# A change to a kernel

A Trainium2 kernel in raw Bass. Each change is traced through the code before it is run; then its result is given, and at the end why.

## The kernel

This version passes the check below. Parts that the changes do not touch are left out, as marked.

~~~python
from collections import namedtuple
from contextlib import ExitStack
import numpy as np
import concourse.bass as bass
from concourse import mybir
F32 = mybir.dt.float32
ACT = mybir.ActivationFunctionType
ALU = mybir.AluOpType
AX = mybir.AxisListType
I32 = mybir.dt.int32
B, CH, IMG, P = 16, 3, 128, 16
D, F, NH = 192, 768, 12
NI, NT = (IMG // P) ** 2, 32
N = NI + NT
GS = 4
NG = B // GS
HC = 96
TA, TB = GS * NI, GS * N
HD, HD2 = D // NH, 64
DI, KC = 2 * D, 4
TILES_A, TILES_B = TA // 128, TB // 128
KP = CH * P * P // 128
EXPERTS = NH - 2
# ... lines 24 to 27 left out
DVE_LESS = 8
FIRST_K = {"b_u": 1}
V96 = {"tok_g": 0, "tok_ff2_b": 2, "ln1_g": 4, "ln1_b": 6, "ln2_g": 8, "ln2_b": 10, "ln3_g": 12, "ln3_b": 14,
       "tok_b": 16, "n": 18}
A_H_ORDER = (0, 2, 4, 1, 3, 5)
A_PARTS = ((128, slice(0, 8)), (64, slice(8, 12)))
PAIR_AT = {0: (0, 0), 1: (1, 0), 2: (2, 0), 4: (0, 1), 5: (1, 1), 3: (2, 1)}
# ... lines 35 to 74 stand in the diff
    order, placed = [], {}
    for word in text.split():
        word, _, bank = word.partition("=")
        word, _, group = word.partition(":")
# ... lines 79 to 112 left out
for twin, chain in TWIN.items():
# ... lines 114 to 156 left out
    "b_qT": 2, "b_kB": 4, "b_mid": 3, "proj_b": 1, "tproj_b": 1, "bias_cols": 1,
    "b_vB": 1, "b_sub": 9, "b_exp": 6, "b_pT": 3, "b_w": 9, "b_oT": 4, "x2_tm": 3,
    "hx": 2, "b_h": 2, "h2_tm": 3,
}
# ... lines 161 to 167 stand in the diff
for name_ in BANKS:
    if name_ not in ("warm",) and name_[0] not in TWIN:
        of_chain = PER_A if name_[0] == "a" and name_ not in ONCE else PER_C if name_[0] == "c" else PER_B
        of_chain[filled(name_)] = len({unit[1] for unit in ORDER if unit[0] == name_})
PER_GROUP = {**PER_A, **PER_B, **PER_C, **{"early_" + n_: k for n_, k in PER_A.items()},
             **{"late_" + n_: k for n_, k in PER_C.items()}}
TO_SP = (filled("a_em"), filled("a_ht"))
LATEST = ("x1_tm", "x_u", "x_stats", "x_root", filled("a_out"))
# ... lines 176 to 180 left out
    before = SHARED[name]
# ... lines 182 to 187 left out
def program(nc, xT, txtT, patchT, ident, peT, mask, prio, vec96, vec128, patch_b, tok_ff1, tok_ff2, tok_qkv, tok_proj,
            in_proj, out_proj, qkv, attn_proj, ffn1, ffn2, ffn2_b, cqkv, cproj, cproj_b, cgate, out):
    ctx = ExitStack()
    with ctx:
# ... lines 192 to 217 left out
        ones_row = sb("ones_row", [128, 2])
# ... lines 219 to 234 left out
        w_cgate = sb("w_cgate", [128, 2, EXPERTS + 4])
# ... lines 236 to 269 left out
        bT = sb("bT", [128, 2, TB])
        side_c = sb("side_c", [128, 2 * TB + TILES_B * D])
        cT, out_rows = cut(side_c, (2, TB), (TILES_B, D))
        xlT = sb("xlT", [128, 2, TB])
        u2 = sb("u2", [128, TILES_B, D])
        n0, n1 = DI // 128 * GS * (N + KC - 1), DI // 128 * TB
        xpad = attn[:, 0:n0].rearrange("p (c s t) -> p c s t", c=DI // 128, s=GS)
        cv = attn[:, n0:n0 + n1].rearrange("p (c s t) -> p c s t", c=DI // 128, s=GS)
        sz = attn[:, n0 + n1:n0 + 2 * n1].rearrange("p (c t) -> p c t", c=DI // 128)
# ... lines 279 to 284 stand in the diff
        b_oT = heads[0:HC + 1, 2 * TB:4 * TB].rearrange("p (c t) -> p c t", c=2)
        b_vB_all = heads[:, 4 * TB:].rearrange("p (s h d) -> p s h d", s=GS, h=NH)
        c_v_all = heads[:, 0:2 * NH * HD2].rearrange("p (b h d) -> p b h d", b=2, h=NH)
        b_vB, c_v = b_vB_all[0:N], c_v_all[0:N]
        b_kB = sb("b_kB", [128, 2 * 2 * 6 * N])
        b_kBv = b_kB[:, 0:2 * 2 * TB].rearrange("p (o c t) -> p o c t", o=2, c=2)
        w_parity = sb("w_parity", [128, 2])
        c_oT = b_kB[:, :].rearrange("p (c t) -> p c t", c=NH * HD2 // 128)
        pr_all = sb("pr", [128, 2, NH * N])
        pr = pr_all[0:N]
        pT_all = sb("pT", [128, NH, N])
        pT = pT_all[0:N]
# ... lines 297 to 304 left out
        c_qT, = cut(side_q, (NH // 2, TB))
        b_h = c_oT
        last_row = b_kB
        c_kT, = cut(side_k, (NH // 2, TB))
# ... lines 309 to 312 left out
        ss = sb("ss", [128, 2 * NH])
# ... lines 314 to 324 left out
        e_xr, e_u = cut(pT_all.rearrange("p h t -> p (h t)"), (TILES_B, D), (TILES_B, D))
# ... lines 326 to 345 left out
        S = {}
# ... lines 347 to 360 left out
        s_ones = sem("ones_row")
# ... lines 362 to 380 left out
            def upto(self, name, group, k=None):
                return upto(self.own(name), group, k)
# ... lines 383 to 386 left out
        def upto(name, group, k=None):
            return base(name) + group * PER_GROUP[name] + (PER_GROUP[name] if k is None else k)
        def slot(w, unit):
            first = PLACES.bank[w.unit(unit)]
            if BANKS[unit[0]] == 1:
                return psum_all[:, first, :]
            return psum_all[:, first:first + BANKS[unit[0]], :]
        waited = {}
        def reads_before(w, unit, *own):
            most = {w.own(name): upto(w.own(name), w.count(unit), k) for name, k in own}
            for name, k, group in sorted(PLACES.over[w.unit(unit)], key=ORDER.index, reverse=True):
                for read, n in READ_BY[name](k):
                    before = 0 if name in ONCE else done_before(name[0], group)
                    most[read] = max(most.get(read, 0), upto(read, before, n))
            new = {name: value for name, value in most.items() if value > waited.get(S[name].name, 0)}
            for name, value in new.items():
                waited[S[name].name] = value
            return [(S[name], value) for name, value in new.items()]
        def fill_count(w, unit):
            return w.upto(filled(unit[0]), w.count(unit), unit[1] + 1 - FIRST_K.get(unit[0], 0))
        def fill_sem(w, unit):
            return w.S[filled(unit[0])]
        def run(eng, steps):
            views, seen_warm = {}, False
            for name, k, group in ORDER:
                if plain(name) not in steps:
                    continue
                single = name in ONCE or name in ("warm",)
                chain, of = ("a", 1) if single else (name[0], group)
                first = (chain, of) in (("d", 0), ("a", 1), ("b", 0), ("c", 0))
                if name == "warm":
                    first, seen_warm = not seen_warm, True
                if (chain, of, first) not in views:
                    views[chain, of, first] = Where(chain, of, first)
# ... lines 421 to 426 stand in the diff
            return v_bias[0:rows, VB[name] + c:VB[name] + c + 1]
        def col128(name, c=0):
            return v128[:, V128[name] + c:V128[name] + c + 1]
        block = ctx.enter_context(nc.Block())
        def lapped_rows(eng, name, dst, src, rows=HC, cols=None):
            cols = cols or ((slice(0, src.shape[2]), slice(0, src.shape[2])),)
            for dst_rows, part, src_rows, from_part in ((slice(0, HC), 0, slice(0, HC), 0),
                                                        (slice(HC, 128), 0, slice(0, 128 - HC), 1),
                                                        (slice(0, HC - 64), 1, slice(64, HC), 0),
                                                        (slice(HC - 64, HC - 64 + rows), 1, slice(0, rows), 1)):
                for to, at in cols:
                    eng.dma_start(dst[dst_rows, part, to], src[src_rows, from_part, at]).then_inc(loads[name], 16)
        def split_rows(eng, name, dst, src, cols):
            for dst_rows, part, src_rows in ((slice(0, HC), 0, slice(0, HC)),
# ... lines 441 to 444 left out
                for to, at in cols:
                    eng.dma_start(dst[dst_rows, part, to], src[src_rows, from_part, at]).then_inc(loads[name], 16)
# ... lines 447 to 449 left out
        def bias_row(eng, at, src, rows=1):
            n = src.shape[0] // rows
            eng.dma_start(bias_rows[at:at + rows, 0:n], src.rearrange("(c p) -> c p", p=n)).then_inc(loads["cols"], 16)
# ... lines 453 to 466 left out
        def _(sp):
# ... lines 468 to 499 left out
            def a_em(w, _):
# ... lines 501 to 505 left out
            def a_ht(w, _):
# ... lines 507 to 517 left out
        def _(pe):
# ... lines 519 to 523 left out
            def split_product(outs, lhs, rhs, last, narrow_first, halves=(0, 1, 0), banks=None, lapped=True):
                banks = banks or list(range(len(outs)))
                for narrow in ((1, 0) if narrow_first else (0, 1)):
                    opens, closes = narrow == int(narrow_first), narrow != int(narrow_first)
                    for n, out_ap in enumerate(outs):
                        r = slice(halves[n] * 64, halves[n] * 64 + 64) if narrow else slice(0, 128)
                        kc = (halves[n] if narrow else 1 - halves[n]) if lapped else narrow
                        m = pe.matmul(out_ap, lhs(n, kc, r), rhs(n, kc, r), start=opens and banks[n] not in banks[:n],
                                      stop=closes and banks[n] not in banks[n + 1:])
                m.then_inc(last, 1)
# ... lines 534 to 569 left out
            def narrow_first(w, unit):
                return w.unit(unit) in NARROW_FIRST
# ... lines 572 to 596 left out
                for sem_read, value in reads_before(w, ("a_bc", 0)):
# ... lines 598 to 602 left out
                  .then_inc(fill_sem(w, ("a_bc", 0)), 1)
            def a_em(w, _):
                pe.wait_ge(w.S["x_in"], w.upto("x_in", w.a))
                for sem_read, value in reads_before(w, ("a_em", 0)):
# ... lines 607 to 614 left out
                m.then_inc(fill_sem(w, ("a_em", 0)), 1)
            def a_x0(w, _):
                pe.wait_ge(w.S["a_xn"], w.upto("a_xn", w.a))
                for sem_read, value in reads_before(w, ("a_x0", 0)):
# ... lines 619 to 624 left out
                m.then_inc(fill_sem(w, ("a_x0", 0)), 1)
# ... lines 626 to 628 left out
                for sem_read, value in reads_before(w, ("a_f1", j)):
# ... lines 630 to 641 left out
                            fill_sem(w, ("a_f1", j)), narrow_first(w, ("a_f1", j)))
            def a_f2(w, j):
                for sem_read, value in reads_before(w, ("a_f2", j), ("a_h", 6 * j + 1)):
# ... lines 645 to 653 left out
                m.then_inc(fill_sem(w, ("a_f2", j)), 1)
            def a_h2(w, j):
                for sem_read, value in reads_before(w, ("a_h2", j), ("a_h", 6 * j + 1)):
# ... lines 657 to 666 left out
                m.then_inc(fill_sem(w, ("a_h2", j)), 1)
            def a_qk(w, _):
                pe.wait_ge(w.S["x1T"], w.upto("x1T", w.a))
                for sem_read, value in reads_before(w, ("a_qk", 0)):
# ... lines 671 to 676 left out
                              lambda n, kc, r: w.x.x1T[r, kc, :], fill_sem(w, ("a_qk", 0)), narrow_first(w, ("a_qk", 0)), banks=[0, 1, 0],
# ... lines 678 to 680 left out
                for sem_read, value in reads_before(w, ("a_v", 0)):
# ... lines 682 to 694 left out
                m.then_inc(fill_sem(w, ("a_v", 0)), 1)
# ... lines 696 to 698 left out
                for sem_read, value in reads_before(w, ("a_s", t2)):
# ... lines 700 to 707 left out
                m.then_inc(fill_sem(w, ("a_s", t2)), 1)
            def a_pt(w, t2):
                pe.wait_ge(w.S["a_exp"], w.upto("a_exp", w.a, t2 + 1))
                for sem_read, value in reads_before(w, ("a_pt", t2)):
# ... lines 712 to 716 left out
                m.then_inc(fill_sem(w, ("a_pt", t2)), 1)
# ... lines 718 to 720 left out
                for sem_read, value in reads_before(w, ("a_o", t2)):
# ... lines 722 to 729 left out
                m.then_inc(fill_sem(w, ("a_o", t2)), 1)
            def a_ot(w, t2):
                pe.wait_ge(w.S["a_on"], w.upto("a_on", w.a, 2 * t2 + 2))
                for sem_read, value in reads_before(w, ("a_ot", t2)):
# ... lines 734 to 737 left out
                m.then_inc(fill_sem(w, ("a_ot", t2)), 1)
            def a_pr(w, _):
                pe.wait_ge(w.S["a_oT"], w.upto("a_oT", w.a))
                for sem_read, value in reads_before(w, ("a_pr", 0)):
# ... lines 742 to 749 left out
                           lambda kc, k: w.x.a_oT[0:k, kc, :], fill_sem(w, ("a_pr", 0)) if c else None)
# ... lines 751 to 753 left out
                for sem_read, value in reads_before(w, ("a_ht", 0)):
# ... lines 755 to 760 left out
                m.then_inc(fill_sem(w, ("a_ht", 0)), 1)
# ... lines 762 to 766 left out
                        for sem_read, value in reads_before(w, ("a_u", 0)):
                            pe.wait_ge(sem_read, value)
                    m = turned(t, tile, w.x.u)
                m.then_inc(fill_sem(w, ("a_u", 0)), 1)
# ... lines 771 to 781 left out
                        for sem_read, value in reads_before(w, ("b_u", n)):
                            pe.wait_ge(sem_read, value)
                    m = turned(t, tile, w.x.u if n == 1 else u2)
                m.then_inc(fill_sem(w, ("b_u", n)), 1)
            def c_u(w, _):
                pe.wait_ge(w.S["ln_u"], w.upto("ln_u", w.group))
                for sem_read, value in reads_before(w, ("c_u", 0)):
# ... lines 789 to 792 left out
                m.then_inc(fill_sem(w, ("c_u", 0)), 1)
            def a_in(w, j):
                pe.wait_ge(w.S["x_lnT"], w.upto("x_lnT", w.a, 2))
                for sem_read, value in reads_before(w, ("a_in", j)):
# ... lines 797 to 802 left out
                            lambda c, kc, r: xlT[r, kc, :], fill_sem(w, ("a_in", j)), narrow_first(w, ("a_in", j)))
# ... lines 804 to 812 left out
            def a_out(w, tile):
                pe.wait_ge(w.S["gate"], w.upto("gate", w.a))
                for sem_read, value in reads_before(w, ("a_out", tile)):
# ... lines 816 to 818 left out
                tm_product(w, ("a_out", tile), w.x.cv.rearrange("p c s t -> p c (s t)"), w_out, DI // 128)
            def b_qk(w, _):
                pe.wait_ge(w.S["lnT"], w.upto("lnT", w.b, 2))
                for sem_read, value in reads_before(w, ("b_qk", 0)):
# ... lines 823 to 827 left out
                            lambda c, kc, r: bT[r, kc, :], fill_sem(w, ("b_qk", 0)), narrow_first(w, ("b_qk", 0)))
            def b_v(w, _):
                pe.wait_ge(w.S["lnT"], w.upto("lnT", w.b, 2))
                for sem_read, value in reads_before(w, ("b_v", 0)):
# ... lines 832 to 837 left out
                              lambda s, kc, r: w_qkv[r, kc, 2 * D:3 * D], fill_sem(w, ("b_v", 0)), narrow_first(w, ("b_v", 0)), (0, 1, 0, 1),
                              [0, 1, 0, 1])
            def b_s(w, s):
                pe.wait_ge(w.S["b_kB"], w.upto("b_kB", w.b))
                pe.wait_ge(w.S["b_qT"], w.upto("b_qT", w.b))
                for sem_read, value in reads_before(w, ("b_s", s)):
                    pe.wait_ge(sem_read, value)
                t = slot(w, ("b_s", s))
                for pair in (0, 1, 2, 4, 5, 3):
# ... lines 847 to 850 left out
                    for of in range(GS):
                        at = of * N + s * 32
# ... lines 853 to 856 left out
                m.then_inc(fill_sem(w, ("b_s", s)), 1)
# ... lines 858 to 863 left out
            def b_pt(w, s):
                pe.wait_ge(w.S["b_w"], w.upto("b_w", w.b, 3 * s + 3))
                for sem_read, value in reads_before(w, ("b_pt", s)):
# ... lines 867 to 871 left out
                m.then_inc(fill_sem(w, ("b_pt", s)), 1)
            def b_o(w, s):
                for sem_read, value in reads_before(w, ("b_o", s), ("b_pT", 3), ("b_vB", 1)):
                    pe.wait_ge(sem_read, value)
                t = slot(w, ("b_o", s))
                for h in range(NH):
                    c, row = h // 6, h % 6 // 2 * 2 * HD
                    at = PAIR_AT[h // 2][0] * 4 + PAIR_AT[h // 2][1] * 2 + h % 2
                    m = pe.matmul(t[row:row + 2 * HD, c * N:(c + 1) * N], b_vB_all[:, s, h, :], b_pT[:, at, s, :],
                                  start=(h % 2 == 0), stop=(h % 2 == 1))
                m.then_inc(fill_sem(w, ("b_o", s)), 1)
            def samples_of(tile):
                return -(-(tile + 1) * 128 // N)
            def b_pr(w, tile):
                for sem_read, value in reads_before(w, ("b_pr", tile), ("b_oT", samples_of(tile))):
                    pe.wait_ge(sem_read, value)
                t = slot(w, ("b_pr", tile))
# ... lines 889 to 892 left out
                chunks(t[:, 0:D], lambda kc, k: b_oT[0:k, kc, tile * 128:(tile + 1) * 128],
                       lambda kc, k: w_proj[0:k, kc, :], fill_sem(w, ("b_pr", tile)))
            def b_f1(w, j):
                pe.wait_ge(w.S["lnT"], w.upto("lnT", w.b, 4))
                for sem_read, value in reads_before(w, ("b_f1", j)):
# ... lines 898 to 901 left out
                three_banks([t[:, c, 0:TB] for c in range(3)],
                            lambda c, kc, r: w_ff1[r, kc, (3 * j + c) * 128:(3 * j + c + 1) * 128],
                            lambda c, kc, r: bT[r, kc, :], fill_sem(w, ("b_f1", j)), narrow_first(w, ("b_f1", j)))
            def b_f2(w, tile):
                pe.wait_ge(w.S["b_h"], w.upto("b_h", w.b, 1))
                for sem_read, value in reads_before(w, ("b_f2", tile)):
# ... lines 908 to 910 left out
                tm_product(w, ("b_f2", tile), b_h, w_ff2, F // 128, halves="b_h")
            def c_g(w, _):
                pe.wait_ge(w.S["c_T"], w.upto("c_T", w.c))
                for sem_read, value in reads_before(w, ("c_g", 0)):
                    pe.wait_ge(sem_read, value)
                t = slot(w, ("c_g", 0))
# ... lines 917 to 923 stand in the diff
                for sem_read, value in reads_before(w, ("c_qk", tile)):
                    pe.wait_ge(sem_read, value)
                t = slot(w, ("c_qk", tile))
                gated_weights(w)
                three_banks([t[:, n, :] for n in range(3)],
                            lambda n, kc, r: w.y.cT[r, kc, tile * 128:(tile + 1) * 128],
                            lambda n, kc, r: w_cqkv[r, kc, n * 512:(n + 1) * 512], fill_sem(w, ("c_qk", tile)),
                            narrow_first(w, ("c_qk", tile)))
            def c_qt(w, tile):
                pe.wait_ge(w.S["qkn"], w.upto("qkn", w.c, tile + 1))
                pe.wait_ge(w.S["qk_root"], w.upto("qk_root", w.c, (tile + 1) * (ROOT_STEPS + 1)))
                for sem_read, value in reads_before(w, ("c_qt", tile)):
                    pe.wait_ge(sem_read, value)
                t = slot(w, ("c_qt", tile))
# ... lines 938 to 940 left out
                m.then_inc(fill_sem(w, ("c_qt", tile)), 1)
            def c_v_(w, s):
                pe.wait_ge(w.S["c_T"], w.upto("c_T", w.c))
                for sem_read, value in reads_before(w, ("c_v", s)):
                    pe.wait_ge(sem_read, value)
# ... lines 946 to 956 stand in the diff
                    for odd in (1, 0):
# ... lines 958 to 965 stand in the diff
            def c_pt(w, s):
                pe.wait_ge(w.S["c_w"], w.upto("c_w", w.c, 4 * s + 4))
                for sem_read, value in reads_before(w, ("c_pt", s)):
# ... lines 969 to 983 stand in the diff
                for sem_read, value in reads_before(w, ("c_pr", tile), ("c_oT", samples_of(tile))):
                    pe.wait_ge(sem_read, value)
                if w.first:
                    pe.wait_ge(loads["cproj"], 16 * n_loads["cproj"])
                tm_product(w, ("c_pr", tile), w.y.c_oT, w_cproj, NH * HD2 // 128)
            def warm(w, k):
                for sem_read, value in reads_before(w, ("warm", k)):
                    pe.wait_ge(sem_read, value)
                t = slot(w, ("warm", k))
# ... lines 993 to 1003 left out
        def _(act):
            for part in range(3):
                j = slice(2 * part, 2 * part + 2)
                act.dma_start(e_x_in[:, j, :], xT[0, :, j]).then_inc(loads[f"patch{part}"], 16)
# ... lines 1008 to 1017 left out
            def a_f1(w, j):
                act.wait_ge(fill_sem(w, ("a_f1", j)), fill_count(w, ("a_f1", j)))
# ... lines 1020 to 1022 left out
                for c in A_H_ORDER:
                    act.activation(w.x.a_h[:, c, :], t[:, c // 2, c % 2 * TA:(c % 2 + 1) * TA], ACT.Gelu_apprx_tanh,
                                   bias=bias_col("tok_ff1", c)).then_inc(w.S["a_h"], 1)
            def a_qk(w, _):
                act.wait_ge(fill_sem(w, ("a_qk", 0)), fill_count(w, ("a_qk", 0)))
# ... lines 1028 to 1036 left out
            def a_v(w, _):
                act.wait_ge(fill_sem(w, ("a_v", 0)), fill_count(w, ("a_v", 0)))
# ... lines 1039 to 1044 left out
            def a_e(w, t2):
                act.wait_ge(w.S["a_sub"], w.upto("a_sub", w.a, 2 * t2 + 2))
                act.activation(w.x.a_p[:, t2, :], w.x.a_p[:, t2, :], ACT.Exp, scale=HD ** -0.5).then_inc(w.S["a_exp"], 1)
            def a_pt(w, t2):
                act.wait_ge(fill_sem(w, ("a_pt", t2)), fill_count(w, ("a_pt", t2)))
# ... lines 1050 to 1052 left out
            def a_ot(w, t2):
                act.wait_ge(fill_sem(w, ("a_ot", t2)), fill_count(w, ("a_ot", t2)))
# ... lines 1055 to 1058 left out
            def a_ht(w, _):
                act.wait_ge(w.S["x_stats"], w.upto("x_stats", w.a, TILES_B))
                act.wait_ge(fill_sem(w, ("a_ht", 0)), fill_count(w, ("a_ht", 0)))
# ... lines 1062 to 1066 left out
            def a_u(w, _):
                act.wait_ge(fill_sem(w, ("a_u", 0)), fill_count(w, ("a_u", 0)))
                t = slot(w, ("a_u", 0))
                act.activation(xlT[:, 0, :], t[:, 0, 0:TB], ACT.Identity, scale=split_col("ln1_g", 0),
                               bias=split_col("ln1_b", 0)).then_inc(w.S["x_lnT"], 1)
            def b_u(w, n):
                act.wait_ge(fill_sem(w, ("b_u", n)), fill_count(w, ("b_u", n)))
                t = slot(w, ("b_u", n))
                act.activation(bT[:, 0, :], t[:, 0, 0:TB], ACT.Identity, scale=split_col(f"ln{n + 1}_g", 0),
# ... lines 1076 to 1082 stand in the diff
                if j == 0:
                    for c in range(3):
                        m = act.activation(w.x.xpad[:, c, :, KC - 1:], t[:, c, 0:TB].rearrange("p (s t) -> p s t", s=GS),
                                           ACT.Copy)
                    m.then_inc(w.S["in_rows"], 1)
                    return
                act.activation(w.x.sz, t[:, :, 0:TB], ACT.Silu).then_inc(w.S["in_rows"], 1)
            def a_cv(w, c):
                act.wait_ge(w.S["conv"], w.upto("conv", w.a, (c + 1) * KC))
                act.activation(w.x.cv[:, c], w.x.cv[:, c], ACT.Silu).then_inc(w.S["conv_act"], 1)
            def b_qk(w, _):
                act.wait_ge(s_set, 6)
                act.wait_ge(fill_sem(w, ("b_qk", 0)), fill_count(w, ("b_qk", 0)))
# ... lines 1096 to 1098 left out
                act.activation(b_qT[:, 0, :], t[:, 0, 0:TB], ACT.Identity, bias=bias_col("q")).then_inc(w.S["b_qT"], 1)
                act.activation(b_qT[0:64, 1, :], t[0:64, 1, 0:TB], ACT.Identity, bias=bias_col("q", 1, 64))\
                   .then_inc(w.S["b_qT"], 1)
                for odd in range(2):
                    act.activation(b_kBv[:, odd, 0, :], t[:, 2, 0:TB], ACT.Identity, scale=w_parity[:, odd:odd + 1],
                                   bias=k_bias[:, odd, 0:1]).then_inc(w.S["b_kB"], 1)
                    act.activation(b_kBv[0:64, odd, 1, :], t[64:128, 1, 0:TB], ACT.Identity,
                                   scale=w_parity[0:64, odd:odd + 1], bias=k_bias[0:64, odd, 1:2])\
                       .then_inc(w.S["b_kB"], 1)
            def b_v(w, _):
                act.wait_ge(fill_sem(w, ("b_v", 0)), fill_count(w, ("b_v", 0)))
# ... lines 1110 to 1116 left out
            def numerators(w, stage, s, head):
# ... lines 1118 to 1120 left out
                for h in range(DVE_LESS, NH):
                    m = act.activation(e[:, s % 2, h * N:(h + 1) * N], t[0:rows, h // 4, h % 4 * N:(h % 4 + 1) * N], ACT.Exp,
                                       scale=head ** -0.5, bias=less[0:rows, s % 2, h - DVE_LESS:h - DVE_LESS + 1])
                m.then_inc(w.S[stage + "_exp"], 1)
                act.wait_ge(w.S[stage + "_sub"], w.upto(stage + "_sub", w.count(stage), 3 * s + 3))
                part = e[:, s % 2, 0:DVE_LESS * N]
                act.activation(part, part, ACT.Exp, scale=head ** -0.5).then_inc(w.S[stage + "_exp"], 1)
            def b_pt(w, s):
                act.wait_ge(fill_sem(w, ("b_pt", s)), fill_count(w, ("b_pt", s)))
# ... lines 1130 to 1137 left out
            def b_o(w, s):
                act.wait_ge(fill_sem(w, ("b_o", s)), fill_count(w, ("b_o", s)))
                t = slot(w, ("b_o", s))
                act.activation(b_oT[0:HC, :, s * N:(s + 1) * N], t[0:HC, 0:2 * N].rearrange("p (c t) -> p c t", c=2),
                               ACT.Copy).then_inc(w.S["b_oT"], 1)
            def b_f1(w, j):
                act.wait_ge(fill_sem(w, ("b_f1", j)), fill_count(w, ("b_f1", j)))
# ... lines 1145 to 1148 left out
            def c_g(w, _):
                act.wait_ge(w.S["g_step"], w.upto("g_step", w.c, 4))
                act.activation(gsm[:, 1], gsm[:, 1], ACT.Exp).then_inc(w.S["g_exp"], 1)
            def c_qk(w, tile):
                act.wait_ge(fill_sem(w, ("c_qk", tile)), fill_count(w, ("c_qk", tile)))
                t = slot(w, ("c_qk", tile))
                if tile > 0:
                    act.wait_ge(w.S["ss"], w.upto("ss", w.c, tile))
                if tile == 1 and w.chain == "c" and w.group < 2:
                    act.wait_ge(w.S[filled("a_em")], w.upto(filled("a_em"), w.a))
                act.activation(sq.rearrange("p (b n) -> p b n", b=3), t[:, :, :], ACT.Square).then_inc(w.S["sq"], 1)
                if tile == 2:
                    act.wait_ge(fill_sem(w, ("c_qt", 0)), fill_count(w, ("c_qt", 0)))
                act.activation(qkn[tile % 2].rearrange("p (b n) -> p b n", b=3), t[:, :, :], ACT.Copy)\
                   .then_inc(w.S["qk_raw"], 1)
            def c_qt(w, tile):
                if w.first:
                    act.wait_ge(loads["tables"], 16 * n_loads["tables"])
                act.wait_ge(fill_sem(w, ("c_qt", tile)), fill_count(w, ("c_qt", tile)))
                t = slot(w, ("c_qt", tile))
                tv = t[:, :, :].rearrange("p b (n t) -> p (b n) t", t=128)
                cols = slice(tile * 128, (tile + 1) * 128)
                act.activation(w.y.c_qT[:, :, cols], tv[:, 0:6, :], ACT.Identity, scale=col128("q_w"), bias=col128("q_b"))
                act.activation(w.y.c_kT[:, :, cols], tv[:, 6:12, :], ACT.Identity, scale=col128("k_w"),
                               bias=col128("k_b")).then_inc(w.S["c_qkT"], 1)
            def c_v_(w, s):
                act.wait_ge(fill_sem(w, ("c_v", s)), fill_count(w, ("c_v", s)))
# ... lines 1176 to 1184 stand in the diff
                t = slot(w, ("c_o", s))
                act.activation(w.y.c_oT[:, :, s * N:(s + 1) * N].rearrange("p (b n) t -> p b n t", b=2),
                               t[:, :, 0:3 * N].rearrange("p b (n t) -> p b n t", t=N), ACT.Copy)\
                   .then_inc(w.S["c_oT"], 1)
            def c_pr(w, tile):
                if tile == TILES_B - 1:
                    act.wait_ge(w.S["out_tm"], w.upto("out_tm", w.c))
                    act.dma_start(out[w.group], w.y.out_rows[:, :, :]).then_inc(w.S["out_dma"], 16)
            run(act, {"c_pr": c_pr, "a_f1": a_f1, "a_qk": a_qk, "a_v": a_v, "a_e": a_e, "a_pt": a_pt,
# ... lines 1194 to 1200 left out
        def _(dve):
# ... lines 1202 to 1239 left out
            def a_en(w, _):
                dve.wait_ge(fill_sem(w, ("a_em", 0)), fill_count(w, ("a_em", 0)))
# ... lines 1242 to 1259 left out
            def a_x0(w, _):
                dve.wait_ge(fill_sem(w, ("a_x0", 0)), fill_count(w, ("a_x0", 0)))
# ... lines 1262 to 1269 left out
            def a_f2(w, j):
                dve.wait_ge(fill_sem(w, ("a_f2", j)), fill_count(w, ("a_f2", j)))
                t, bias = slot(w, ("a_f2", j))[:, 0:TA], split_col("tok_ff2_b", 0)
# ... lines 1273 to 1278 left out
            def a_h2(w, j):
                dve.wait_ge(fill_sem(w, ("a_h2", j)), fill_count(w, ("a_h2", j)))
                t, bias = slot(w, ("a_h2", j))[:, 0:TA], split_col("tok_ff2_b", 1)[64:128]
# ... lines 1282 to 1287 left out
                else:
                    part = hT[64:128, 1, :, 0:NI]
# ... lines 1290 to 1294 left out
            def a_s(w, t2):
                dve.wait_ge(fill_sem(w, ("a_s", t2)), fill_count(w, ("a_s", t2)))
# ... lines 1297 to 1302 left out
            def a_o(w, t2):
                dve.wait_ge(fill_sem(w, ("a_o", t2)), fill_count(w, ("a_o", t2)))
# ... lines 1305 to 1310 left out
            def a_pr(w, _):
                dve.wait_ge(fill_sem(w, ("a_pr", 0)), fill_count(w, ("a_pr", 0)))
# ... lines 1313 to 1328 left out
            def normalise(w, name, dst, src, mean, scale):
                for tile in range(TILES_B):
                    dve.tensor_scalar(dst[:, tile, :], src[:, tile, :], mean[:, tile, 0:1], scale[:, tile:tile + 1],
                                      ALU.subtract, ALU.mult).then_inc(w.S[name], 1)
            def a_ht(w, _):
                dve.wait_ge(fill_sem(w, ("a_ht", 0)), fill_count(w, ("a_ht", 0)))
# ... lines 1335 to 1344 left out
            def a_u(w, _):
                dve.wait_ge(fill_sem(w, ("a_u", 0)), fill_count(w, ("a_u", 0)))
                t = slot(w, ("a_u", 0))
                dve.tensor_scalar(xlT[:, 1, :], t[:, 1, 0:TB], split_col("ln1_g", 1), split_col("ln1_b", 1),
                                  ALU.mult, ALU.add).then_inc(w.S["x_lnT"], 1)
            def b_u(w, n):
                dve.wait_ge(fill_sem(w, ("b_u", n)), fill_count(w, ("b_u", n)))
                t = slot(w, ("b_u", n))
                dve.tensor_scalar(bT[:, 1, :], t[:, 1, 0:TB], split_col(f"ln{n + 1}_g", 1),
# ... lines 1354 to 1361 stand in the diff
                    dve.memset(w.x.xpad[:, :, :, 0:KC - 1], 0.0).then_inc(w.S["pad"], 1)
            def a_cv(w, c):
                if w.first:
                    dve.wait_ge(loads["tables"], 16 * n_loads["tables"])
# ... lines 1366 to 1378 left out
            def a_gt(w, c):
# ... lines 1380 to 1391 left out
            def a_out(w, tile):
                residual(w, ("a_out", tile), "x1_tm", w.x.xr, (w.S["y_tm"], w.upto("y_tm", w.a, tile + 1)))
# ... lines 1394 to 1437 left out
            def b_pr(w, tile):
                sum_and_norm(w, ("b_pr", tile), "x2_tm", w.x.xr, 0)
            def b_f2(w, tile):
                sum_and_norm(w, ("b_f2", tile), "h2_tm", hx, 1, (w.S["hx"], w.upto("hx", w.b)) if tile == 0 else None)
            def c_g(w, _):
                dve.wait_ge(fill_sem(w, ("c_g", 0)), fill_count(w, ("c_g", 0)))
# ... lines 1444 to 1497 left out
                tiles = [(unit[0][0], unit[2], unit[1]) for unit in ORDER if plain(unit[0]) == "c_qk"]
# ... lines 1499 to 1505 left out
                dve.wait_ge(w.S["ss"], w.upto("ss", w.c, tile + 1))
# ... lines 1507 to 1518 left out
                residual(w, ("c_pr", tile), "out_tm", w.y.out_rows)
# ... lines 1520 to 1710 left out
~~~

## The check

Each version is built for the chip and then run in the instruction-level simulator with its race detector on. The run must end, and the outputs must be finite and agree with the reference within bounds. A version can fail by a data race, a semaphore race, a deadlock, NaN or inf, wrong values, a read of memory that it has not written, or a refusal by the build. The simulator fills memory that was never written with NaN and refuses most reads of bytes that still belong to an earlier tile.

## Change 1, to the kernel above

~~~diff
--- before.py
+++ after.py
@@ -35,40 +35,39 @@
 VB = {"ff1": 0, "q": 6, "k": 8, "tok_ff1": 10, "tok_q": 16, "tok_k": 18, "n": 20, "v": 20, "tok_v": 22}
 V128 = {"conv_w": 0, "conv_b": 12, "q_w": 15, "q_b": 16, "k_w": 17, "k_b": 18, "n": 19}
 STEPS_TEXT = """
-    d_en:0 d_em:0 d_x0:0 warm.1=2 a_bc=7 a_en:1 d_f1.0:0=1 a_em:1 d_f2.0:0 d_h2.0:0=3 a_x0:1 d_qk:0=2 a_f1.0:1
-    d_e.0:0 d_s.0:0=0 a_f2.0:1=2 a_h2.0:1=4 d_s.1:0=0 d_pt.0:0=4 d_v:0 d_e.1:0 a_qk:1=5 d_o.0:0=1 d_pt.1:0 a_tb
-    d_ot.0:0 d_o.1:0=2 a_wc.0 warm.0=5 d_ot.1:0 d_pr:0=3 a_e.0:1 a_s.0:1 d_f1.1:0=5 a_wc.1 a_e.1:1 a_s.1:1
-    d_f2.1:0=0 d_h2.1:0=1 d_ht:0 a_v:1 a_pt.0:1=5 a_o.0:1=5 a_pt.1:1 d_u:0=6 a_wc.2 a_ot.0:1=1 a_o.1:1=5 d_in.0:0
-    a_ot.1:1=6 d_cv.0:0 a_pr:1=0 d_in.1:0=1 d_cv.1:0 d_cv.2:0 d_gt.0:0 d_gt.1:0 a_f1.1:1=4 d_gt.2:0 d_out.0:0
-    d_out.1:0=0 d_out.2:0=3 a_f2.1:1=7 a_h2.1:1=4 b_u.1:0=5 a_ht:1 b_qk:0 a_u:1=6 b_v:0 b_e.0:0 b_s.0:0 b_s.1:0
-    b_e.1:0 b_n.0:0 b_n.1:0 a_pb a_in.0:1=1 b_pt.0:0=2 b_s.2:0 b_e.2:0 b_n.2:0 b_pt.1:0 a_in.1:1 b_pt.2:0=0
-    b_o.0:0=7 b_o.1:0=0 b_o.2:0=6 b_o.3:0=2 a_cv.0:1 a_cv.1:1 a_cv.2:1 b_pr.0:0=5 warm.2 a_gt.0:1 a_gt.1:1 a_gt.2:1
-    b_pr.1:0=4 b_pr.2:0=3 a_em:2=1 a_out.0:1=7 b_u.2:0 a_out.1:1=4 a_out.2:1=7 a_en:2 b_f1.0:0=2 b_f1.1:0 b_u.1:1=0
-    b_f2.0:0 b_f2.1:0=3 a_wc.3 b_f2.2:0=4 b_qk:1=5 b_v:1=2 c_u:0 a_x0:2 b_s.0:1 b_e.0:1 b_n.0:1 a_f1.0:2=0 b_s.1:1
-    b_e.1:1 a_f2.0:2 a_h2.0:2=7 b_pt.0:1 b_s.2:1=4 b_n.1:1 b_e.2:1 a_qk:2 c_v.0:0 b_n.2:1 c_g:0=7 b_pt.1:1=2
-    b_pt.2:1 a_s.0:2 a_v:2=2 b_o.0:1=5 b_o.1:1=6 b_o.2:1=3 a_s.1:2=6 a_e.0:2 a_pt.0:2=2 b_pr.0:1=1 b_pr.1:1
-    a_o.0:2=2 a_e.1:2 a_pt.1:2=0 b_o.3:1=6 a_ot.0:2=5 a_o.1:2 c_qk.0:0=0 a_ot.1:2 c_qk.1:0 a_pr:2=0 b_pr.2:1
-    c_qt.0:0=1 c_qk.2:0=4 a_f1.1:2 c_qt.1:0=5 a_f2.1:2=3 b_u.2:1=1 a_h2.1:2 c_s.0:0=5 c_s.1:0 c_n.0:0 c_e.0:0
-    c_v.1:0 c_e.1:0 c_n.1:0 b_f1.0:1 b_f1.1:1 a_ht:2=3 b_f2.0:1 b_f2.1:1 c_pt.0:0 c_qt.2:0 b_f2.2:1=6 a_u:2=0
-    c_o.0:0 c_pt.1:0=5 c_s.2:0=2 c_s.3:0 c_e.2:0 c_e.3:0 c_v.2:0 c_n.2:0 a_in.0:2=2 a_in.1:2=5 c_o.1:0=3 c_v.3:0=0
-    c_n.3:0 c_pt.2:0=5 a_cv.0:2 a_cv.1:2 c_pr.0:0=2 c_o.2:0=5 c_pt.3:0=1 a_gt.0:2 a_cv.2:2 a_gt.1:2 c_pr.1:0=0
-    c_o.3:0=1 a_gt.2:2 a_out.0:2=4 a_out.1:2=5 a_out.2:2=7 c_pr.2:0=5 c_u:1=2 b_u.1:2 c_g:1=5 b_qk:2=2 a_en:3
-    a_em:3=6 b_s.0:2 b_v:2=5 a_x0:3=3 b_e.0:2 b_s.1:2=4 b_e.1:2 warm.3=7 b_n.0:2 b_n.1:2 a_f1.0:3 a_f2.0:3=4
-    a_h2.0:3 b_pt.0:2=0 b_s.2:2=5 b_e.2:2 a_qk:3=0 b_n.2:2 b_pt.1:2=4 a_v:3 b_pt.2:2 a_s.0:3 b_o.0:2=2 b_o.1:2=1
-    b_o.2:2 a_s.1:3=1 a_e.0:3 a_pt.0:3 b_pr.0:2 a_e.1:3 a_o.0:3 a_pt.1:3 a_ot.0:3 b_o.3:2=0 a_o.1:3=1 b_pr.1:2=5
-    b_pr.2:2 a_ot.1:3=4 c_qk.0:1=0 c_qk.1:1=3 c_v.0:1=1 a_pr:3 c_qt.0:1 c_qk.2:1=0 a_f1.1:3=4 c_qt.1:1=0 a_f2.1:3=3
-    b_u.2:2=6 c_s.0:1=3 c_s.1:1 a_h2.1:3 c_n.0:1 c_e.0:1 c_e.1:1 c_n.1:1 b_f1.0:2 b_f1.1:2 c_v.1:1 a_ht:3=3
-    c_qt.2:1=0 c_pt.0:1=4 b_f2.0:2=7 c_o.0:1=5 c_pt.1:1=2 a_u:3=0 c_s.2:1 c_s.3:1 c_e.2:1 c_e.3:1 c_v.2:1 c_n.2:1
-    a_in.0:3=5 a_cv.0:3 a_cv.1:3 b_f2.1:2 c_o.1:1=3 c_v.3:1 a_in.1:3 c_n.3:1 c_pr.0:1=4 c_pt.2:1=5 a_cv.2:3 a_gt.0:3
-    a_gt.1:3 b_f2.2:2 c_o.2:1=0 c_pt.3:1=4 c_pr.1:1 c_o.3:1 a_gt.2:3 a_out.0:3=7 a_out.1:3=0 a_out.2:3=4 c_pr.2:1=6
-    b_u.1:3=4 b_qk:3 e_u:2=5 b_s.0:3 b_s.1:3=3 b_n.0:3 b_e.0:3 b_e.1:3 b_v:3=6 e_v.0:2 b_n.1:3 b_pt.0:3=4 b_s.2:3=0
-    b_e.2:3 b_n.2:3 e_qk.0:2 b_pt.1:3 b_pt.2:3=5 b_o.0:3 b_o.1:3=7 b_o.2:3=1 b_o.3:3=3 b_pr.0:3=7 b_pr.1:3 b_pr.2:3
-    e_v.1:2=1 e_g:2 e_qt.0:2 b_u.2:3=6 e_qk.1:2 e_qk.2:2=0 b_f1.0:3=3 b_f1.1:3 e_qt.1:2=4 e_s.0:2 e_s.1:2 b_f2.0:3
-    e_n.0:2 e_e.0:2 e_e.1:2 e_n.1:2 e_qt.2:2=0 b_f2.1:3=7 e_pt.0:2=3 e_s.2:2 e_o.0:2=3 e_pt.1:2=5 e_e.2:2 e_v.2:2=3
-    e_s.3:2=5 e_o.1:2=0 e_n.2:2 e_v.3:2=3 e_pr.0:2 e_e.3:2 e_n.3:2 e_pt.2:2=4 b_f2.2:3=1 e_o.2:2=5 e_pt.3:2=0
-    e_pr.1:2=5 e_o.3:2 e_pr.2:2 c_u:3=1 c_g:3=3 c_qk.0:3=5 c_qk.1:3=1 c_qk.2:3 c_qt.0:3=1 c_qt.1:3=5 c_s.0:3=0
-    c_s.1:3=5 c_e.0:3 c_e.1:3 c_v.0:3=3 c_v.1:3 c_qt.2:3 c_n.0:3 c_n.1:3 c_pt.0:3=1 c_s.2:3=5 c_n.2:3 c_o.0:3
-    c_e.2:3 c_v.2:3=2 c_pt.1:3=4 c_s.3:3=0 c_o.1:3=3 c_e.3:3 c_pt.2:3 c_pr.0:3=4 c_v.3:3=0 c_o.2:3=5 c_pt.3:3
+    d_en:0 d_em:0 d_x0:0 warm.1=2 a_bc=7 a_en:1 d_f1.0:0=1 a_em:1 d_f2.0:0 d_h2.0:0=3 a_x0:1 d_qk:0=2 a_f1.0:1 d_e.0:0
+    d_s.0:0=0 a_f2.0:1=2 a_h2.0:1=4 d_s.1:0=0 d_pt.0:0=4 d_v:0 d_e.1:0 a_qk:1=5 d_o.0:0=1 d_pt.1:0 a_tb d_ot.0:0
+    d_o.1:0=2 a_wc.0 warm.0=5 d_ot.1:0 d_pr:0=3 a_e.0:1 a_s.0:1 d_f1.1:0=5 a_wc.1 a_e.1:1 a_s.1:1 d_f2.1:0=0
+    d_h2.1:0=1 d_ht:0 a_v:1 a_pt.0:1=5 a_o.0:1=5 a_pt.1:1 d_u:0=6 a_wc.2 a_ot.0:1=1 a_o.1:1=5 d_in.0:0 a_ot.1:1=6
+    d_cv.0:0 a_pr:1=0 d_in.1:0=1 d_cv.1:0 d_cv.2:0 d_gt.0:0 d_gt.1:0 a_f1.1:1=4 d_gt.2:0 d_out.0:0 d_out.1:0=0
+    d_out.2:0=3 a_f2.1:1=7 a_h2.1:1=4 b_u.1:0=5 a_ht:1 b_qk:0 a_u:1=6 b_v:0 b_e.0:0 b_s.0:0 b_s.1:0 b_e.1:0 b_n.0:0
+    b_n.1:0 a_pb a_in.0:1=1 b_pt.0:0=2 b_s.2:0 b_e.2:0 b_n.2:0 b_pt.1:0 a_in.1:1 b_pt.2:0=0 b_o.0:0=7 b_o.1:0=0
+    b_o.2:0=6 b_o.3:0=2 a_cv.0:1 a_cv.1:1 a_cv.2:1 b_pr.0:0=5 warm.2 a_gt.0:1 a_gt.1:1 a_gt.2:1 b_pr.1:0=4 b_pr.2:0=3
+    a_em:2=1 a_out.0:1=7 b_u.2:0 a_out.1:1=4 a_out.2:1=7 a_en:2 b_f1.0:0=2 b_f1.1:0 b_u.1:1=0 b_f2.0:0 b_f2.1:0=3
+    a_wc.3 b_f2.2:0=4 b_qk:1=5 b_v:1=2 c_u:0 a_x0:2 b_s.0:1 b_e.0:1 b_n.0:1 a_f1.0:2=0 b_s.1:1 b_e.1:1 a_f2.0:2
+    a_h2.0:2=7 b_pt.0:1 b_s.2:1=4 b_n.1:1 b_e.2:1 a_qk:2 c_v.0:0 b_n.2:1 c_g:0=7 b_pt.1:1=2 b_pt.2:1 a_s.0:2 a_v:2=2
+    b_o.0:1=5 b_o.1:1=6 b_o.2:1=3 a_s.1:2=6 a_e.0:2 a_pt.0:2=2 b_pr.0:1=1 b_pr.1:1 a_o.0:2=2 a_e.1:2 a_pt.1:2=0
+    b_o.3:1=6 a_ot.0:2=5 a_o.1:2 c_qk.0:0=0 a_ot.1:2 c_qk.1:0 a_pr:2=0 b_pr.2:1 c_qt.0:0=1 c_qk.2:0=4 a_f1.1:2
+    c_qt.1:0=5 a_f2.1:2=3 b_u.2:1=1 a_h2.1:2 c_s.0:0=5 c_s.1:0 c_n.0:0 c_e.0:0 c_v.1:0 c_e.1:0 c_n.1:0 b_f1.0:1
+    b_f1.1:1 a_ht:2=3 b_f2.0:1 b_f2.1:1 c_pt.0:0 c_qt.2:0 b_f2.2:1=6 a_u:2=0 c_o.0:0 c_pt.1:0=5 c_s.2:0=2 c_s.3:0
+    c_e.2:0 c_e.3:0 c_v.2:0 c_n.2:0 a_in.0:2=2 a_in.1:2=5 c_o.1:0=3 c_n.3:0 c_pt.2:0=5 a_cv.0:2 a_cv.1:2 c_pr.0:0=2
+    c_o.2:0=5 c_pt.3:0=1 a_gt.0:2 a_cv.2:2 a_gt.1:2 c_pr.1:0=0 c_o.3:0=1 a_gt.2:2 a_out.0:2=4 a_out.1:2=5 a_out.2:2=7
+    c_pr.2:0=5 c_u:1=2 b_u.1:2 c_g:1=5 b_qk:2=2 a_en:3 a_em:3=6 b_s.0:2 b_v:2=5 a_x0:3=3 b_e.0:2 b_s.1:2=4 b_e.1:2
+    warm.3=7 b_n.0:2 b_n.1:2 a_f1.0:3 a_f2.0:3=4 a_h2.0:3 b_pt.0:2=0 b_s.2:2=5 b_e.2:2 a_qk:3=0 b_n.2:2 b_pt.1:2=4
+    a_v:3 b_pt.2:2 a_s.0:3 b_o.0:2=2 b_o.1:2=1 b_o.2:2 a_s.1:3=1 a_e.0:3 a_pt.0:3 b_pr.0:2 a_e.1:3 a_o.0:3 a_pt.1:3
+    a_ot.0:3 b_o.3:2=0 a_o.1:3=1 b_pr.1:2=5 b_pr.2:2 a_ot.1:3=4 c_qk.0:1=0 c_qk.1:1=3 c_v.0:1=1 a_pr:3 c_qt.0:1
+    c_qk.2:1=0 a_f1.1:3=4 c_qt.1:1=0 a_f2.1:3=3 b_u.2:2=6 c_s.0:1=3 c_s.1:1 a_h2.1:3 c_n.0:1 c_e.0:1 c_e.1:1 c_n.1:1
+    b_f1.0:2 b_f1.1:2 c_v.1:1 a_ht:3=3 c_qt.2:1=0 c_pt.0:1=4 b_f2.0:2=7 c_o.0:1=5 c_pt.1:1=2 a_u:3=0 c_s.2:1 c_s.3:1
+    c_e.2:1 c_e.3:1 c_v.2:1 c_n.2:1 a_in.0:3=5 a_cv.0:3 a_cv.1:3 b_f2.1:2 c_o.1:1=3 a_in.1:3 c_n.3:1 c_pr.0:1=4
+    c_pt.2:1=5 a_cv.2:3 a_gt.0:3 a_gt.1:3 b_f2.2:2 c_o.2:1=0 c_pt.3:1=4 c_pr.1:1 c_o.3:1 a_gt.2:3 a_out.0:3=7
+    a_out.1:3=0 a_out.2:3=4 c_pr.2:1=6 b_u.1:3=4 b_qk:3 e_u:2=5 b_s.0:3 b_s.1:3=3 b_n.0:3 b_e.0:3 b_e.1:3 b_v:3=6
+    e_v.0:2 b_n.1:3 b_pt.0:3=4 b_s.2:3=0 b_e.2:3 b_n.2:3 e_qk.0:2 b_pt.1:3 b_pt.2:3=5 b_o.0:3 b_o.1:3=7 b_o.2:3=1
+    b_o.3:3=3 b_pr.0:3=7 b_pr.1:3 b_pr.2:3 e_v.1:2=1 e_g:2 e_qt.0:2 b_u.2:3=6 e_qk.1:2 e_qk.2:2=0 b_f1.0:3=3 b_f1.1:3
+    e_qt.1:2=4 e_s.0:2 e_s.1:2 b_f2.0:3 e_n.0:2 e_e.0:2 e_e.1:2 e_n.1:2 e_qt.2:2=0 b_f2.1:3=7 e_pt.0:2=3 e_s.2:2
+    e_o.0:2=3 e_pt.1:2=5 e_e.2:2 e_v.2:2=3 e_s.3:2=5 e_o.1:2=0 e_n.2:2 e_pr.0:2 e_e.3:2 e_n.3:2 e_pt.2:2=4 b_f2.2:3=1
+    e_o.2:2=5 e_pt.3:2=0 e_pr.1:2=5 e_o.3:2 e_pr.2:2 c_u:3=1 c_g:3=3 c_qk.0:3=5 c_qk.1:3=1 c_qk.2:3 c_qt.0:3=1
+    c_qt.1:3=5 c_s.0:3=0 c_s.1:3=5 c_e.0:3 c_e.1:3 c_v.0:3=3 c_v.1:3 c_qt.2:3 c_n.0:3 c_n.1:3 c_pt.0:3=1 c_s.2:3=5
+    c_n.2:3 c_o.0:3 c_e.2:3 c_v.2:3=2 c_pt.1:3=4 c_s.3:3=0 c_o.1:3=3 c_e.3:3 c_pt.2:3 c_pr.0:3=4 c_o.2:3=5 c_pt.3:3
     c_n.3:3 c_pr.1:3=1 c_o.3:3=5 c_pr.2:3=2
     """
 def units(text):
@@ -161,7 +160,7 @@
 PER_C = {
     "c_T": 2, "h2b": 1, "g_step": 23, "g_exp": 1, "gates": 2, "sq": 3, "qk_raw": 3, "ss": 3, "qk_root": 3 * (ROOT_STEPS + 1),
     "qkn": 3,
-    "c_qkT": 3, "c_v": 4, "c_mid": 4, "c_sub": 12, "c_exp": 8, "c_pT": 4, "c_w": 16, "c_oT": 4, "out_tm": 3, "out_dma": 16,
+    "c_qkT": 3, "c_v": 3, "c_mid": 4, "c_sub": 12, "c_exp": 8, "c_pT": 4, "c_w": 16, "c_oT": 4, "out_tm": 3, "out_dma": 16,
 }
 def filled(name):
     return "filled_" + name
@@ -279,6 +278,7 @@
         qkw = 2 * NH * HD2
         squares = sb("squares", [128, 2 * qkw])
         sq = squares[:, 0:qkw]
+        c_last = squares[:, 0:NH * HD2].rearrange("p (h d) -> p h d", h=NH)
         qkn = (squares[:, qkw:2 * qkw], x_in[:, :, :].rearrange("p j t -> p (j t)"))
         heads = sb("heads", [128, 4 * TB + GS * NH * 2 * HD])
         b_qT = heads[:, 0:2 * TB].rearrange("p (c t) -> p c t", c=2)
@@ -421,6 +421,12 @@
                 steps[plain(name)](views[chain, of, first], k)
         def rows_of(w, stage):
             return (128, pr_all) if stage == "b" else (N, w.y.pr)
+        def tokens_of(ap, s):
+            return ap[:, s * 128:s * 128 + N] if s < GS - 1 else ap.rearrange("p (x y) -> p x y", y=128)[:, :, N:128]
+        def values_of(w, s, rows):
+            if s == GS - 1:
+                return c_last[0:rows]
+            return (c_v_all if rows == 128 else w.y.c_v)[:, s % 2]
         def split_col(name, part):
             return v_split[:, part, V96[name]:V96[name] + 1]
         def bias_col(name, c=0, rows=128):
@@ -917,7 +923,7 @@
                 gated_weights(w)
                 k14 = EXPERTS + 4
                 split_product([t[0:N, s * k14:(s + 1) * k14] for s in range(GS)],
-                              lambda s, kc, r: w.y.cT[r, kc, s * N:(s + 1) * N],
+                              lambda s, kc, r: tokens_of(w.y.cT[r, kc, :], s),
                               lambda s, kc, r: w_cgate[r, kc, :], fill_sem(w, ("c_g", 0)), narrow_first(w, ("c_g", 0)), (0,) * GS, [0] * GS)
             def c_qk(w, tile):
                 pe.wait_ge(w.S["c_T"], w.upto("c_T", w.c))
@@ -946,11 +952,11 @@
                 t = slot(w, ("c_v", s))
                 gated_weights(w)
                 half, f0 = NH * HD2 // 2, 2 * NH * HD2
-                split_product([t[0:N, n, 0:half] for n in range(2)], lambda n, kc, r: w.y.cT[r, kc, s * N:(s + 1) * N],
+                split_product([t[:, n, 0:half] for n in range(2)], lambda n, kc, r: w.y.cT[r, kc, s * 128:(s + 1) * 128],
                               lambda n, kc, r: w_cqkv[r, kc, f0 + n * half:f0 + (n + 1) * half],
                               fill_sem(w, ("c_v", s)), narrow_first(w, ("c_v", s)))
             def c_s(w, s):
-                for sem_read, value in reads_before(w, ("c_s", s), ("c_qkT", ((s + 1) * N - 1) // 128 + 1)):
+                for sem_read, value in reads_before(w, ("c_s", s), ("c_qkT", min(s + 1, TILES_B))):
                     pe.wait_ge(sem_read, value)
                 t = slot(w, ("c_s", s))
                 for n in range(NH // 2):
@@ -958,8 +964,8 @@
                         r, at = slice(HD2 * odd, HD2 * odd + HD2), odd * (NH // 2) + n
                         if at == 4:
                             pe.wait_ge(w.S["c_mid"], w.upto("c_mid", w.c, s + 1))
-                        m = pe.matmul(t[0:N, at // 4, (at % 4) * N:(at % 4 + 1) * N], w.y.c_qT[r, n, s * N:(s + 1) * N],
-                                      w.y.c_kT[r, n, s * N:(s + 1) * N], start=True, stop=True)
+                        m = pe.matmul(t[0:N, at // 4, (at % 4) * N:(at % 4 + 1) * N], tokens_of(w.y.c_qT[r, n, :], s),
+                                      tokens_of(w.y.c_kT[r, n, :], s), start=True, stop=True)
                         if at == 7:
                             m.then_inc(w.S["c_mid"], 1)
                 m.then_inc(fill_sem(w, ("c_s", s)), 1)
@@ -969,15 +975,15 @@
                     pe.wait_ge(sem_read, value)
                 turn_p(w, ("c_pt", s), s)
             def c_o(w, s):
-                for sem_read, value in reads_before(w, ("c_o", s), ("c_pT", s + 1), ("c_v", min(s + 2, GS))):
+                for sem_read, value in reads_before(w, ("c_o", s), ("c_pT", s + 1), ("c_v", min(s + 1, TILES_B))):
                     pe.wait_ge(sem_read, value)
                 if w.first:
                     pe.wait_ge(s_pad, 4)
                 t = slot(w, ("c_o", s))
-                of, by = (w.y.c_v, w.y.pT) if w.chain == "e" else (c_v_all, pT_all)
+                rows, by = (N, w.y.pT) if w.chain == "e" else (128, pT_all)
                 for h in range(NH):
                     n, row = h // 2, h % 2 * HD2
-                    m = pe.matmul(t[row:row + HD2, n // 3, (n % 3) * N:(n % 3 + 1) * N], of[:, s % 2, h, :],
+                    m = pe.matmul(t[row:row + HD2, n // 3, (n % 3) * N:(n % 3 + 1) * N], values_of(w, s, rows)[:, h, :],
                                   by[:, h % 2 * (NH // 2) + n, :], start=True, stop=True)
                 m.then_inc(fill_sem(w, ("c_o", s)), 1)
             def c_pr(w, tile):
@@ -1076,7 +1082,11 @@
                                bias=split_col(f"ln{n + 1}_b", 0)).then_inc(w.S["lnT"], 1)
             def c_u(w, _):
                 act.wait_ge(fill_sem(w, ("c_u", 0)), fill_count(w, ("c_u", 0)))
-                act.activation(w.y.cT[:, 0, :], slot(w, ("c_u", 0))[:, 0, 0:TB], ACT.Copy).then_inc(w.S["c_T"], 1)
+                t, to = slot(w, ("c_u", 0))[:, 0, 0:TB], w.y.cT[:, 0, :].rearrange("p (x y) -> p x y", y=128)
+                first = (GS - 1) * N
+                act.activation(to[:, :, 0:N], t[:, 0:first].rearrange("p (x y) -> p x y", y=N), ACT.Copy)
+                act.activation(to[:, :, N:128], t[:, first:].rearrange("p (x y) -> p x y", y=128 - N), ACT.Copy)\
+                   .then_inc(w.S["c_T"], 1)
             def a_in(w, j):
                 act.wait_ge(fill_sem(w, ("a_in", j)), fill_count(w, ("a_in", j)))
                 t = slot(w, ("a_in", j))
@@ -1176,9 +1186,11 @@
                 t = slot(w, ("c_v", s))
                 if s >= 2:
                     act.wait_ge(w.S["c_oT"], w.upto("c_oT", w.c, s - 1))
-                half = NH * HD2 // 2
-                act.activation(w.y.c_v[:, s % 2, :, :].rearrange("p (b h) d -> p b h d", b=2),
-                               t[0:N, :, 0:half].rearrange("p b (h d) -> p b h d", d=HD2), ACT.Copy)\
+                of = t[:, :, 0:NH * HD2 // 2].rearrange("p b (h d) -> p b h d", d=HD2)
+                act.activation(w.y.c_v[:, s % 2, :, :].rearrange("p (b h) d -> p b h d", b=2), of[0:N], ACT.Copy)
+                if s == 0:
+                    act.wait_ge(w.S["ss"], w.upto("ss", w.c))
+                act.activation(c_last[s * 32:(s + 1) * 32].rearrange("p (b h) d -> p b h d", b=2), of[N:128], ACT.Copy)\
                    .then_inc(w.S["c_v"], 1)
             def c_o(w, s):
                 act.wait_ge(fill_sem(w, ("c_o", s)), fill_count(w, ("c_o", s)))
@@ -1354,8 +1366,12 @@
                                   split_col(f"ln{n + 1}_b", 1), ALU.mult, ALU.add).then_inc(w.S["lnT"], 1)
             def c_u(w, _):
                 dve.wait_ge(fill_sem(w, ("c_u", 0)), fill_count(w, ("c_u", 0)))
-                dve.tensor_scalar(w.y.cT[:, 1, :], slot(w, ("c_u", 0))[:, 1, 0:TB], ones_row[:, 1:2], ones_row[:, 0:1],
-                                  ALU.mult, ALU.add).then_inc(w.S["c_T"], 1)
+                t, to = slot(w, ("c_u", 0))[:, 1, 0:TB], w.y.cT[:, 1, :].rearrange("p (x y) -> p x y", y=128)
+                first = (GS - 1) * N
+                for part, of in ((to[:, :, 0:N], t[:, 0:first]), (to[:, :, N:128], t[:, first:])):
+                    m = dve.tensor_scalar(part, of.rearrange("p (x y) -> p x y", x=GS - 1), ones_row[:, 1:2], ones_row[:, 0:1],
+                                          ALU.mult, ALU.add)
+                m.then_inc(w.S["c_T"], 1)
             def a_in(w, j):
                 if j == 0:
                     dve.wait_ge(fill_sem(w, ("a_in", 0)), fill_count(w, ("a_in", 0)))
~~~

### Trace

1. The diff, hunk by hunk.
 - `STEPS_TEXT`: reflowed; `c_v.3:0`, `c_v.3:1`, `e_v.3:2` and `c_v.3:3` are gone. The banks marked with `=` for the other units appear unchanged.
 - `PER_C`: `"c_v"` goes from 4 to 3.
 - `c_last`: a new view of `squares[:, 0:768]`, over the first half of `sq`.
 - `tokens_of`, `values_of`: helpers for the new column order and for picking the V buffer.
 - PE `c_g`: stationary columns through `tokens_of`.
 - PE `c_v`: output on 128 partitions, lhs columns `s*128:(s+1)*128`.
 - PE `c_s`: waits for `min(s+1, 3)` of `c_qkT`; q and k through `tokens_of`.
 - PE `c_o`: waits for `min(s+1, 3)` of `c_v`; V through `values_of`.
 - ACT and DVE `c_u`: two writes each into `cT` parts 0 and 1.
 - ACT `c_v`: two copies, the second into `c_last`, with a new wait on `ss` at s == 0.

2. Sizes: NI = 64, N = 96, GS = 4, TB = 384, TILES_B = 3, NH*HD2 = 768, qkw = 1536. In the new `cT`, tile x holds 96 tokens of sample x and then tokens 32x..32x+31 of sample 3. In `c_u`, `first` = 288. The source `t[:, 0:288]` splits as 3 x 96 and `t[:, 288:384]` as 3 x 32 (128 - 96). The destinations are `to[:, :, 0:96]` and `to[:, :, 96:128]`. DVE uses `x=GS - 1` = 3, giving the same 96 and 32. All 384 columns of both parts are written.

3. Does `c_T` still cover both writes? It counts 2 per group, one from ACT and one from DVE, each on the second instruction. The Trainium skill's PSUM page calls the ScalarE and VectorE queues strict FIFO, and engine-attached increments fire on completion. The first write precedes the counted one on the same engine, so the count of 2 stands.

4. Reading the columns. `tokens_of(ap, 0)` is 0:96, `tokens_of(ap, 2)` is 256:352, and `tokens_of(ap, 3)` is [3, 32] at columns 96, 224 and 352. The last flattens to tokens 0..95 of sample 3 in order, 96 columns, with partitions from dim 0 only. q and k follow `cT` tile by tile, so `c_s(0)` needs tile 0 (wait 1), `c_s(1)` needs 2, and `c_s(2)` and `c_s(3)` need 3. Those waits match.

5. PE `c_v(s)` fills 128 rows x 384 columns in two banks, 1536 bytes in each, within 2 KiB. ACT copies rows 0:96 to `w.y.c_v[:, s % 2]` and rows 96:128 to `c_last[s*32:(s+1)*32]`. Input starts at partition 96 and outputs at 0, 32 and 64, with 32 partitions each. Together they form tokens 0..95 of sample 3. The fill is one per unit, three in total, agreeing with `PER_C`.

6. `c_o`: for s = 0, 1, 2 the wait is 1, 2, 3, and for s = 3 it is 3. Slot reuse: `c_v(2)` writes slot 0 after `w.upto("c_oT", w.c, 1)`, meaning `c_o(0)` has been evacuated. For chain c, `values_of(w, 3, 128)` also reads `c_last[96:128]`. Those partitions hold squares from `act.activation(sq.rearrange(...), t[:, :, :], ACT.Square)`, if that ran on 128 partitions beforehand, so they were written. The zeroing of the matching `pT_all` rows sits behind `s_pad`, whose writer is left out.

7. Can the next group's squares overwrite `c_last` while `c_o(3)` reads it? ACT `c_qk` first waits for its own fill. In the text `c_o.3:0` stands before `c_qk.0:1`, `c_o.3:1` before `e_qk.0:2`, and `e_o.3:2` before `c_qk.0:3`. The TensorE page says MATMULs complete in program order, so that fill implies the V read has finished.

8. Can this group's own squares damage `c_last`? The bytes are shared, so every `c_qk` of the group must finish with `sq` before `c_v.0` writes. The added guard is `if s == 0: act.wait_ge(w.S["ss"], w.upto("ss", w.c))`. With k None, `upto` gives `base + group*3 + 3`: all three tiles of the current group. In group 0 that is base + 3.

9. Who raises `ss` to 3? `"ss": 3` in `PER_C` is one per tile. ACT `c_qk` waits `w.upto("ss", w.c, tile)` before overwriting `sq` for tile > 0, so the increment for tile k marks the end of reading tile k's squares. DVE waits for `tile + 1` afterwards. The incrementing line itself is left out, but the third increment belongs to tile 2, whose squares come from the ACT instruction in `c_qk(w, 2)`. The guard therefore requires ACT to have already issued `c_qk.2` of that group.

10. Is that so on ACT's queue? `run(eng, steps)` walks `for name, k, group in ORDER` and calls `steps[plain(name)]` directly, so each engine emits its steps in text order. The text for group 0 reads: `a_qk:2 c_v.0:0 b_n.2:1 c_g:0=7 ... c_qk.0:0=0 a_ot.1:2 c_qk.1:0 ... c_qt.0:0=1 c_qk.2:0=4`. `c_v.0:0` comes before all three `c_qk` units of its group.

11. By hand on ACT: it passes the `c_v.0:0` fill wait, copies rows 0:96, and then waits for `ss` >= base + 3. At that point `ss` for group 0 has received nothing, because no Square for group 0 has been issued. Those Squares sit behind this wait in the same instruction stream. Even if PE filled `c_qk.0:0`, only ACT writes `sq` from it. DVE then has no squares for that tile. ACT waits for its own later instruction and never moves.

12. Could the left-out lines undo this? Lines 79 to 112 finish parsing and make `ORDER`, and 1194 to 1200 hold the rest of ACT's dictionary. The printed loop gives one order for all engines, and nothing printed defers `c_v` on ACT. An earlier group cannot supply the count either: group 0 is the first with an `ss`, and the value is cumulative.

13. The remaining groups. Group 1 reads `c_qk.0:1=0 c_qk.1:1=3 c_v.0:1=1 a_pr:3 c_qt.0:1 c_qk.2:1=0`, so the third Square is again behind the wait. For group 2, `e_v.0:2` stands before `e_qk.0:2`. Only group 3 has `c_v.0:3` after `c_qk.2:3`. Three of the four groups would block, and group 0 is met first.

14. Weighing. Layout, shapes, V counts and reuse of `c_last` across groups hold up. The `ss` wait protects the aliased bytes but is placed, for group 0, ahead of the ACT instructions that lead to its increments. That is independent of timing, and no race or wrong value in the changed code is reached before it. The forecast is a deadlock with ACT held at `c_v.0:0` on `ss`.

Verdict before the run: it deadlocks (chance of passing: 4 in 100).

### Result

The version was refused by the build.

~~~text
AssertionError: matmul: the stationary operand (lhsT) lowers to [[1344, 128], [128, 3], [1, 32]], which must be a [K, M] pattern with exactly one free dimension (got 3 dims including the partition dim); slice or rearrange lhsT so its free dims merge (the compiler back end: "RHS AP can only have one free dimension")
  line 1002, in _: run(pe, {"warm": warm, "a_bc": a_bc, "a_em": a_em, "a_x0": a_x0, "a_f1": a_f1, "a_h2": a_h2, "a_tb": a_tb,
  line 421, in run: steps[plain(name)](views[chain, of, first], k)
  line 925, in c_g: split_product([t[0:N, s * k14:(s + 1) * k14] for s in range(GS)],
  line 537, in split_product: m = pe.matmul(out_ap, lhs(n, kc, r), rhs(n, kc, r), start=opens and banks[n] not in banks[:n],
~~~

## Why change 1 failed

Another version passed the same check. Against the failing version (the hunks that bear on the fault; 2 others are left out):

~~~diff
--- before.py
+++ after.py
@@ -922,9 +922,12 @@
                 t = slot(w, ("c_g", 0))
                 gated_weights(w)
                 k14 = EXPERTS + 4
-                split_product([t[0:N, s * k14:(s + 1) * k14] for s in range(GS)],
-                              lambda s, kc, r: tokens_of(w.y.cT[r, kc, :], s),
-                              lambda s, kc, r: w_cgate[r, kc, :], fill_sem(w, ("c_g", 0)), narrow_first(w, ("c_g", 0)), (0,) * GS, [0] * GS)
+                parts = [(slice(0, N), 0, 0, N)] + [(slice(32 * x, 32 * x + 32), GS - 1, x * 128 + N, 32) for x in range(3)] + \
+                        [(slice(0, N), s, s * 128, N) for s in (1, 2)]
+                split_product([t[rows, s * k14:(s + 1) * k14] for rows, s, at, n in parts],
+                              lambda p, kc, r: w.y.cT[r, kc, parts[p][2]:parts[p][2] + parts[p][3]],
+                              lambda n, kc, r: w_cgate[r, kc, :], fill_sem(w, ("c_g", 0)), narrow_first(w, ("c_g", 0)),
+                              (0,) * len(parts), [0] * len(parts))
             def c_qk(w, tile):
                 pe.wait_ge(w.S["c_T"], w.upto("c_T", w.c))
                 for sem_read, value in reads_before(w, ("c_qk", tile)):
@@ -964,7 +967,7 @@
                         r, at = slice(HD2 * odd, HD2 * odd + HD2), odd * (NH // 2) + n
                         if at == 4:
                             pe.wait_ge(w.S["c_mid"], w.upto("c_mid", w.c, s + 1))
-                        m = pe.matmul(t[0:N, at // 4, (at % 4) * N:(at % 4 + 1) * N], tokens_of(w.y.c_qT[r, n, :], s),
+                        m = pe.matmul(t[0:N, at // 4, (at % 4) * N:(at % 4 + 1) * N], w.y.c_qT[r, n, s * N:(s + 1) * N],
                                       tokens_of(w.y.c_kT[r, n, :], s), start=True, stop=True)
                         if at == 7:
                             m.then_inc(w.S["c_mid"], 1)
@@ -1178,7 +1181,9 @@
                 t = slot(w, ("c_qt", tile))
                 tv = t[:, :, :].rearrange("p b (n t) -> p (b n) t", t=128)
                 cols = slice(tile * 128, (tile + 1) * 128)
-                act.activation(w.y.c_qT[:, :, cols], tv[:, 0:6, :], ACT.Identity, scale=col128("q_w"), bias=col128("q_b"))
+                first = (GS - 1) * N + tile * 32
+                for to, of in ((slice(tile * N, (tile + 1) * N), slice(0, N)), (slice(first, first + 32), slice(N, 128))):
+                    act.activation(w.y.c_qT[:, :, to], tv[:, 0:6, of], ACT.Identity, scale=col128("q_w"), bias=col128("q_b"))
                 act.activation(w.y.c_kT[:, :, cols], tv[:, 6:12, :], ACT.Identity, scale=col128("k_w"),
                                bias=col128("k_b")).then_inc(w.S["c_qkT"], 1)
             def c_v_(w, s):
~~~

The rule comes from the message: the stationary operand must be "a [K, M] pattern with exactly one free dimension".

For s = 3, `tokens_of` returns `ap.rearrange("p (x y) -> p x y", y=128)[:, :, N:128]`: three runs of 32 columns, starting at 96, 224 and 352. A step of 128 over runs of 32 cannot merge. The partition step is the row of `side_c`, 2*384 + 3*192 = 1344, which gives `[[1344, 128], [128, 3], [1, 32]]`. `c_g` passes it as lhsT in `lambda s, kc, r: tokens_of(w.y.cT[r, kc, :], s)`. Samples 0 to 2 are plain slices. The 128 partitions place the refusal in the wide pass of `split_product`.

The passing version cuts sample 3 in `c_g` into three matmuls of 32 contiguous columns, written to output rows 0:32, 32:64 and 64:96. The same operand form stood in `c_s` as `tokens_of(w.y.c_qT[r, n, :], s)`; the build stopped before it. There `c_qt` now stores q in sample order, so `w.y.c_qT[r, n, s * N:(s + 1) * N]` has one free dimension. `tokens_of` remains on `c_kT`, the moving operand. This cures the refusal, because the products stay the same and only legal operands remain.

On a chip. The build refuses this version, so no program exists and nothing reaches a chip.

The trace in hindsight. Step 4 went wrong. It said that the s = 3 pattern "flattens to tokens 0..95 of sample 3 in order, 96 columns, with partitions from dim 0 only". It checked token order and partitions, but assumed that a pattern with two free dims may stand in either matmul place. The printed `pe.matmul(out_ap, lhs(n, kc, r), rhs(n, kc, r), ...)` shows that `tokens_of` feeds the stationary place in `c_g`, and the second argument of the call in `c_s` is the same place. Step 14's "Layout, shapes, V counts ... hold up" repeats the error.

The deadlock of steps 8 to 13 is not run. Its reasoning follows from the printed order: `c_v.0:0` before `c_qk.0:0`, with a wait on `ss` for all three tiles. The passing version ran to its end, so it does not block there, but the printed hunks do not show what differs in its order or its waits. Even if real, it could only be met after the build.

To carry over. When a layout change makes one sample's columns non-contiguous, find for each matmul whether the strided view lands in the stationary or the moving place, and check that the stationary one still merges into a single free dimension.
